# A change to a kernel

A Trainium2 kernel in raw Bass. Each change is traced through the code before it is run; then its result is given, and at the end why.

## The inputs

From the reference program:

~~~python
kernel_name = 'mk_conv_seq_d1_conv_nchw256_r4_8e952e'
~~~

The reference program's inputs, by name, type and shape:

~~~text
x: float32 [32, 64, 16, 16]
L0_conv_dw0_w: float32 [64, 1, 3, 3]
L0_conv_dw0_s: float32 [64]
L0_conv_dw0_b: float32 [64]
L0_conv_f0_w1: float32 [128, 64, 1, 1]
L0_conv_f0_s1: float32 [128]
L0_conv_f0_b1: float32 [128]
L0_conv_f0_w2: float32 [64, 128, 1, 1]
L0_conv_f0_s2: float32 [64]
L0_conv_f0_b2: float32 [64]
L0_conv_wq: float32 [64, 64]
L0_conv_wkv: float32 [128, 64]
L0_conv_pos: float32 [1, 49, 64]
L0_conv_scale_p: float32 [1, 1, 64]
L0_conv_dwc_w: float32 [16, 1, 5, 5]
L0_conv_dwc_b: float32 [16]
L0_conv_proj_w: float32 [64, 64]
L0_conv_proj_b: float32 [64]
L0_conv_dw1_w: float32 [64, 1, 3, 3]
L0_conv_dw1_s: float32 [64]
L0_conv_dw1_b: float32 [64]
L0_conv_f1_w1: float32 [128, 64, 1, 1]
L0_conv_f1_s1: float32 [128]
L0_conv_f1_b1: float32 [128]
L0_conv_f1_w2: float32 [64, 128, 1, 1]
L0_conv_f1_s2: float32 [64]
L0_conv_f1_b2: float32 [64]
~~~

## The kernel

This version passes the check below. Parts that the changes do not touch are left out, as marked.

~~~python
from contextlib import ExitStack
import numpy as np
import concourse.bass as bass
from concourse import mybir
F32 = mybir.dt.float32
ALU = mybir.AluOpType
ACT = mybir.ActivationFunctionType
AX_X = mybir.AxisListType.X
B, C, HW, HID = 32, 64, 16, 128
NH, HD, WR = 4, 16, 7
PX = HW * HW
NG = 8
GP = 2
GC = GP * PX
TOK = WR * HW
NT = 5
NS = 2 * NT - 1
TC = 2 * C
GAP = PX + HW
RING = 3
TILES = 4
EPS = 1e-6
CONSTS = [("ident", 128), ("mask_band", 128), ("mask_bot", 128), ("head_mask", NH),
          ("win_band", 3), ("win_bot", 6), ("pad_sum", 128), ("pad_bot", 128)]
FIRST = [("eye3", 32), ("dw0w", 6), ("dw0s", 2), ("dw0b", 1), ("dw1w", 6), ("dw1s", 2), ("dw1b", 1),
         ("f0b1", 1), ("f0b2", 1), ("f1b1", 1), ("f1b2", 1), ("dwcb", 1), ("projb", 1), ("scale", C), ("pos", C), ("mid", 3), ("mids", 1)]
WEIGHTS = [("w1_0", 128), ("f0s1", 128), ("w2_0", C), ("f0s2", C), ("wqk", 128), ("wv", C),
           ("postok", 2 * C), ("proj", 128), ("w1_1", 128), ("f1s1", 128), ("w2_1", C), ("f1s2", C)]
def columns(table):
    at, out = 0, {}
    for name, n in table:
        out[name] = (at, at + n)
        at += n
    return out, at
CCOL, CTOT = columns(CONSTS)
FCOL, FTOT = columns(FIRST)
WCOL, WTOT = columns(WEIGHTS)
def shape_constants():
    c = np.zeros((128, CTOT), np.float32)
    def put(name):
        a, b = CCOL[name]
        return c[:, a:b]
# ... lines 43 to 45 left out
    wx = np.minimum(tok % HW // WR, 2)
# ... lines 47 to 49 left out
    same = wx[:, None] == wx[None]
# ... lines 51 to 58 left out
    for row, padding in ((TOK, right), (0, below), (1, right | below)):
# ... lines 60 to 64 left out
def window_matrix(w):
    t = np.zeros((TOK, HD, TOK), w.dtype)
    for y_out in range(WR):
        for x_out in range(HW):
            for dy in range(5):
                for dx in range(5):
                    y_in, x_in = y_out + dy - 2, x_out + dx - 2
                    if 0 <= y_in < WR and 0 <= x_in < HW and min(x_in // WR, 2) == min(x_out // WR, 2):
                        t[y_in * HW + x_in, :, y_out * HW + x_out] = w[:, 0, dy, dx]
    return t
class Count:
    def __init__(self, sem):
        self.sem, self.n = sem, 0
    def mark(self, ins):
        ins.then_inc(self.sem, 1)
        self.n += 1
        return self.n
def window_block_kernel(nc, x, first, weights, consts, matrix, x3_out, out):
    x_v = x.rearrange("(g i) (e c) h w -> g c (i e) (h w)", i=2 * GP, e=2)
    out_v = out.rearrange("(g j a) c h w -> g (a c) j (h w)", j=GP, a=2)
    with ExitStack() as ctx:
        def sb(name, *shape, dt=F32):
            return ctx.enter_context(nc.sbuf_tensor(name, list(shape), dt))
        def sem(name):
            return ctx.enter_context(nc.semaphore(name))
        ps = ctx.enter_context(nc.psum_tensor("ps", [128, 8 * 512], F32))
        def bank(k, n=1):
            return ps[:, 512 * k:512 * (k + n)]
        P_DW, P_H, P_QKV, P_KS = 0, 1, 3, 6
# ... lines 94 to 96 left out
        def cc(name, p=128):
            a, b = CCOL[name]
            return cst[0:p, a:b]
        def ww(name, p=128):
            a, b = WCOL[name]
            return wts[0:p, a:b]
        def ff(name, p=128):
            a, b = FCOL[name]
            return fst[0:p, a:b]
        ident = cc("ident")
# ... lines 107 to 112 left out
        x2 = sb("x2", 128, NG, GC)
# ... lines 114 to 128 left out
        t3 = sb("t3", 128, 2, NS, TC)
# ... lines 130 to 132 left out
        kf = sb("kf", 128, NS, C)
        vband = sb("vband", 128, NG, 8, C)
        vbot = sb("vbot", 128, NG, C)
        vmb = sb("vmb", 128, 3, 8, C)
        vmt = sb("vmt", 128, 6, C)
        padk = sb("padk", 32, C)
        kv = sb("kv", 128, 18, C)
        den = sb("den", 128, 5, NS * NH)
        q2 = sb("q2", 128, NS, C)
        qt = sb("qt", 128, GP, PX)
        y = sb("y", 128, NG, GC)
        tband = sb("tband", TOK, HD, TOK)
        tbot = sb("tbot", 128, HD, 64)
        fmband = sb("fmband", TOK, NG * 8, C)
        fmbot = sb("fmbot", 128, NG, C)
# ... lines 148 to 158 left out
        qt_ps, qt_ready, y_ps, y_ready = sem("qt_ps"), sem("qt_ready"), sem("y_ps"), sem("y_ready")
        fm_ps, fm_ready = sem("fm_ps"), sem("fm_ready")
        tp_ps, ysum_ready, pj_ps = sem("tp_ps"), sem("ysum_ready"), sem("pj_ps")
        stored = sem("stored")
        exp_ready, ln_ready, pad_root, warmed = sem("exp_ready"), sem("ln_ready"), sem("pad_root"), sem("warmed")
        pads_ps, projc_read = sem("pads_ps"), sem("projc_read")
        abs_ready, u_ready, taps_ready, ffn_ready = sem("abs_ready"), sem("u_ready"), sem("taps_ready"), sem("ffn_ready")
        qk_ready, pad_ratio, pads_focused = sem("qk_ready"), sem("pad_ratio"), sem("pads_focused")
        x3_stored = sem("x3_stored")
        x3_back = [sem(f"x3_back{k}") for k in range(3)]
        dve_step, pads_taken = sem("dve_step"), sem("pads_taken")
        FM_SLOTS = {4: [0, 1, 2, 3, 4], 8: [5, 6, 7, 8, 9]}
        FM_BANK = [1, 2, 1, 2, 1, 1, 2, 1, 2, 1]
        FM_PARTS = [2, 0, 1, 3, 4, 0, 2, 3, 1, 4]
        LAST = NG + 1
        AHEAD = 2
        FM_FIRST = 5
        DW_BANK = [0, 3] + [0] * 10 + [5, 6, 7, 0]
        TAPPED = 12
        def chunk(c):
            return c // 5, FM_PARTS[c]
        def chunks_before(n):
            return sum(len(chunks) for slot, chunks in FM_SLOTS.items() if slot < n)
        def dw_bank(m):
            return bank(DW_BANK[m])
        def ffn_bank(m):
            return bank(DW_BANK[m] if m > 1 else 0)
        def qkv():
            return ps[:, 512 * P_QKV:512 * P_QKV + 256 * NS].rearrange("p (s n) -> p s n", s=NS)
        def turn_bank(g):
            return bank(1 if g < NG - 1 else 3)
        def project_bank(g):
            return bank(2 if g < NG - 1 else 4)
        def loads(m):
            return 48 * len(range(m % RING, m + 1, RING))
        block = ctx.enter_context(nc.Block())
        def taps_of(m, tile, dx):
            v = xr[:, m % RING, :, 0:PX]
            v = v.rearrange("p (j t) n -> p t j n", j=GP) if m < NG else v.rearrange("p (t j) n -> p t j n", j=GP)
            v = v[:, tile].rearrange("p j (h w) -> p j h w", w=HW)
            return v[:, :, :, max(dx, 0):HW + min(dx, 0)]
        @block.sync
        def _(eng):
            eng.dma_start(fst[:, :], first).then_inc(f_in, 16)
            def load(m):
                if m >= RING:
                    eng.wait_ge(dw_ps, m - RING + 1)
                at = xr[:, m % RING, :, :]
                eng.dma_start(at[32:64, :, 0:PX], x_v[m]).then_inc(xr_in[m % RING], 16)
                eng.dma_start(at[0:32, :, HW:PX], x_v[m][:, :, 0:PX - HW]).then_inc(xr_in[m % RING], 16)
                eng.dma_start(at[64:96, :, 0:PX - HW], x_v[m][:, :, HW:PX]).then_inc(xr_in[m % RING], 16)
            def bounce(g):
                eng.wait_ge(x3_ready, g + 1)
                eng.dma_start(x3_out[g], x3[:, g % 3, :, :].rearrange("p j n -> p (j n)")).then_inc(x3_stored, 16)
            def spread(g):
# ... lines 214 to 218 left out
                eng.wait_ge(dw_ps, m - RING + 1)
                at = xr[:, m % RING, :, :].rearrange("p (t j) n -> p t (j n)", j=GP)
                n = GP * GAP
                src = x3_out[g].rearrange("(t c) n -> c t n", c=32)
                eng.dma_start(at[32:64], src).then_inc(xr_in[m % RING], 16)
                eng.dma_start(at[0:32, :, HW:n], src[:, :, 0:n - HW]).then_inc(xr_in[m % RING], 16)
                eng.dma_start(at[64:96, :, 0:n - HW], src[:, :, HW:n]).then_inc(xr_in[m % RING], 16)
            def store(g):
                eng.wait_ge(res_ready, NG + g + 1)
                eng.dma_start(out_v[g], y[:, g, :].rearrange("p (j n) -> p j n", j=GP)).then_inc(stored, 16)
            half = WCOL["f0s2"][1]
            load(0)
# ... lines 231 to 250 left out
        def _(eng):
            eng.memset(x3[:, :, :, PX:GAP], 0.0).then_inc(zeroed, 1)
            eng.memset(kv[:, 0:4, :], 0.0).then_inc(zeroed, 1)
            eng.memset(tbot[:, :, :], 0.0).then_inc(t_zero, 1)
            eng.wait_ge(c_in, 16)
            def mask_band(g):
                eng.wait_ge(v_ready, 2 * (g + 1))
                if g >= 1:
                    eng.wait_ge(kv_ps, g)
                for w in range(3):
                    last = eng.tensor_scalar(vmb[:, w, :, :], vband[:, g, :, :], cc("win_band")[:, w:w + 1], 0.0,
                                             ALU.mult, ALU.add)
                last.then_inc(vm_ready, 1)
            def mask_bot(g):
                eng.wait_ge(v_ready, 2 * (g + 1))
                if g >= 1:
                    eng.wait_ge(kv_ps, g)
                for w in range(6):
                    last = eng.tensor_scalar(vmt[:, w, :], vbot[:, g, :], cc("win_bot")[:, w:w + 1], 0.0,
                                             ALU.mult, ALU.add)
                last.then_inc(vm_ready, 1)
# ... lines 272 to 275 left out
        def _(eng):
            def widened(m):
                s = m // NG
                eng.wait_ge(dw_ps, m + 1)
                if m >= 2:
                    eng.wait_ge(res_ready, m - 1)
                eng.activation(x1[:, m % 2, :], dw_bank(m), ACT.Identity, bias=ff(f"dw{s}b")).then_inc(x1_ready, 1)
            def hidden(m):
                s = m // NG
                for a in range(2):
                    eng.wait_ge(h_ps, 2 * m + a + 1)
                    if m >= 2 and a == 0:
                        eng.wait_ge(f_ps, m - 1)
                    eng.activation(hid[:, m % 2, a, :], bank(P_H + a), ACT.Relu,
                                   bias=ff(f"f{s}b1")).then_inc(h_ready, 1)
            def take_v(g):
                eng.wait_ge(kraw_ready, g + 1)
                eng.wait_ge(tq_ready, g + 1)
                src = qkv()[:, :, 2 * C:3 * C]
                eng.activation(vband[:, g, :, :].rearrange("p (t a) c -> p a t c", a=2),
                               src[:, 0:8, :].rearrange("p (a t) c -> p a t c", a=2), ACT.Copy).then_inc(v_ready, 1)
                eng.activation(vbot[:, g, :], src[:, 8, :], ACT.Copy).then_inc(v_ready, 1)
            def squares(g):
                eng.wait_ge(tq_ready, g + 1)
                eng.wait_ge(tk_ready, g + 1)
                if g >= 1:
                    eng.wait_ge(ratio_ready, g)
                eng.activation(sq[:, :, :], tqk[:, g % 2, :, :], ACT.Square).then_inc(sq_ready, 1)
            def sixth(g):
                eng.wait_ge(t3_ready, g + 1)
                if g >= 1:
                    eng.wait_ge(ratio_ready, g)
                eng.activation(s6[:, :, :], t3[:, g % 2, :, :], ACT.Square).then_inc(s6_ready, 1)
            def ratio(g):
                eng.wait_ge(ratio_ready, g + 1)
                eng.activation(foc[:, g % 2, :], nrm[:, 3, :], ACT.Sqrt).then_inc(foc_ready, 1)
            def take_qt(g):
                eng.wait_ge(qt_ps, g + 1)
                eng.activation(qt[:, :, :], bank(P_KS).rearrange("p (j n) -> p j n", j=GP), ACT.Copy).then_inc(qt_ready, 1)
            def take_kv(g):
                eng.wait_ge(kv_ps, g + 1)
                if g >= 1:
                    eng.wait_ge(y_ps, g)
                src = ps[:, 512 * P_QKV:512 * P_QKV + 1536].rearrange("p (k n) -> p k n", k=3)[:, :, 0:384]
                for h in range(NH):
                    last = eng.activation(kv[:, :, :].rearrange("p (k s) c -> p k (s c)", k=3)[:, :, h:384:NH],
                                          src[:, :, h:384:NH], ACT.Copy, scale=cc("head_mask")[:, h:h + 1])
                last.then_inc(kv_ready, 1)
            def take_y(g):
                eng.wait_ge(y_ps, g + 1)
                eng.activation(y[:, g, :], bank(0), ACT.Copy).then_inc(y_ready, 1)
            def take_fm(c):
                eng.wait_ge(fm_ps, c + 1)
                half, part = chunk(c)
                if part < 4:
                    src = bank(FM_BANK[c])[0:TOK].rearrange("p (d s h) -> p s d h", d=4, h=NH)
                    dst = fmband[:, 32 * half:32 * half + 32, 16 * part:16 * part + 16]
                else:
                    src = bank(FM_BANK[c])[:, 0:256].rearrange("p (d s h) -> p s d h", d=HD, h=NH)
                    dst = fmbot[:, 4 * half:4 * half + 4, :]
                eng.activation(dst.rearrange("p s (d h) -> p s d h", h=NH), src, ACT.Copy).then_inc(fm_ready, 1)
            eng.wait_ge(f_in, 16)
            eng.wait_ge(abs_ready, 1)
# ... lines 339 to 342 left out
            eng.dma_start(cst[:, :], consts).then_inc(c_in, 16)
            widened(0)
            hidden(0)
            eng.wait_ge(pad_ratio, 1)
            eng.activation(kpn[:, 2:3], kpn[:, 3:4], ACT.Sqrt).then_inc(pad_root, 1)
            widened(1)
            hidden(1)
            take_v(0)
            squares(0)
            widened(2)
            sixth(0)
            hidden(2)
            ratio(0)
            take_v(1)
            widened(3)
            squares(1)
            hidden(3)
            eng.wait_ge(c_in, 16)
            for n in range(2, LAST):
                g1, g2 = n - 1, n - 2
                if n > 2:
                    take_v(g1)
                    take_y(g2 - 1)
                    squares(g1)
                sixth(g1)
                take_kv(g2)
                widened(n + AHEAD)
                take_qt(g2)
                for k in FM_SLOTS.get(n, []):
                    take_fm(k)
                ratio(g1)
                hidden(n + AHEAD)
            take_y(NG - 2)
            take_kv(NG - 1)
            widened(LAST + AHEAD)
            def write_back(g):
                eng.wait_ge(x3_ready, g + 1)
                eng.dma_start(x3_out[g], x3[:, g % 3, :, :].rearrange("p j n -> p (j n)")).then_inc(x3_back[g - 5], 16)
            take_qt(NG - 1)
            write_back(5)
            take_y(NG - 1)
            write_back(6)
            hidden(LAST + AHEAD)
            write_back(7)
            for m in range(LAST + AHEAD + 1, 2 * NG):
                hidden(m)
        @block.tensor
        def _(eng):
            def conv(m):
                s = m // NG
                eng.wait_ge(xr_in[m % RING], loads(m))
                if m == 0:
                    eng.wait_ge(xr_zero, 2)
                elif 2 <= m < 12:
                    eng.wait_ge(res_ready, m)
                elif m == 12:
                    eng.wait_ge(kv_ready, NG)
                elif m == 13:
                    eng.wait_ge(qt_ready, NG)
                elif m == 14:
                    eng.wait_ge(prod_ready, NG)
                elif m == 15:
                    eng.wait_ge(res_ready, 12)
                if m >= TAPPED:
                    for dx, col, n in ((-1, 15, 1), (1, 0, 1), (-1, 1, 14), (1, 1, 14)):
                        for tile in range(TILES):
                            dst = dw_bank(m)[32 * tile:32 * tile + 32].rearrange("p (r w) -> p r w", w=HW)
                            src = xr[:, m % RING, :, 0:PX].rearrange("p (t j) n -> p t j n", j=GP)
                            src = src[:, tile].rearrange("p j (h w) -> p j h w", w=HW)
                            last = eng.matmul(dst[:, :, col:col + n], dwst[:, s, tile % 2, dx + 1, :],
                                              src[:, :, :, col + dx:col + dx + n],
                                              start=(n == 1 or dx == -1), stop=(n == 1 or dx == 1))
                    last.then_inc(dw_ps, 1)
                    return
                for dx in (0, -1, 1):
                    for tile in range(TILES):
                        dst = dw_bank(m)[32 * tile:32 * tile + 32].rearrange("p (r w) -> p r w", w=HW)
                        last = eng.matmul(dst[:, :, max(-dx, 0):HW - max(dx, 0)], dwst[:, s, tile % 2, dx + 1, :],
                                          taps_of(m, tile, dx), start=(dx == 0), stop=(dx == 1))
                last.then_inc(dw_ps, 1)
            def ffn1(m):
                s = m // NG
                eng.wait_ge(x1_ready, m + 1)
                if m >= 1:
                    eng.wait_ge(h_ready, 2 * m)
                n = m - AHEAD
                if m == 2:
                    eng.wait_ge(pads_taken, 1)
                if n >= min(FM_SLOTS):
                    eng.wait_ge(fm_ready, chunks_before(n + 1))
                if FM_FIRST <= n < LAST:
                    eng.wait_ge(x3_ready, n - FM_FIRST + 1)
                elif n == LAST:
                    eng.wait_ge(x3_ready, 7)
                for a in range(2):
                    p = slice(64 * a, 64 * a + 64)
                    eng.matmul(bank(P_H + a), w1t[p, s, :], x1[p, m % 2, :], start=True, stop=True).then_inc(h_ps, 1)
            def ffn2(m):
                s = m // NG
                for a in range(2):
                    eng.wait_ge(h_ready, 2 * m + a + 1)
                    if m == 1 and a == 0:
                        eng.wait_ge(res_ready, 1)
                    if 4 <= m < 12 and a == 0:
                        eng.wait_ge(y_ready, m - 3)
                    last = eng.matmul(ffn_bank(m)[64 * a:64 * a + 64], w2t[:, s, :], hid[:, m % 2, a, :], start=True, stop=True)
                last.then_inc(f_ps, 1)
            def project_qkv(g):
                project_front(g)
                project_back(g)
            def project_front(g):
                if g == 0:
                    eng.wait_ge(qk_ready, 1)
                    eng.wait_ge(x1_ready, 2)
                eng.wait_ge(res_ready, g + 1)
                if g == 1:
                    eng.wait_ge(kraw_ready, 1)
                    eng.wait_ge(tq_ready, 1)
                    eng.wait_ge(v_ready, 2)
                if g >= 2:
                    eng.wait_ge(kv_ready, g - 1)
                    eng.wait_ge(prod_ready, g - 1)
                    eng.wait_ge(qt_ready, g - 1)
                bands(g, (0, 1))
            def bands(g, ts):
                for t in ts:
                    at = PX * (t % 2) + TOK * (t // 2)
                    for a in range(2):
                        p = slice(64 * a, 64 * a + 64)
                        eng.matmul(qkv()[:, 4 * a + t, 0:3 * C], x2[p, g, at:at + 128],
                                   wqkv[p, :, :].rearrange("p s c -> p (s c)"), start=True, stop=True)
            def project_back(g):
                bands(g, (2, 3))
                for j in range(GP):
                    at = PX * j + PX - 32
                    for a in range(2):
                        p, b = slice(64 * a, 64 * a + 64), 32 * (2 * a + j)
                        last = eng.matmul(qkv()[b:b + 32, 8, 0:3 * C], x2[p, g, at:at + 32],
                                          wqkv[p, :, :].rearrange("p s c -> p (s c)"), start=True, stop=True)
                last.then_inc(qkv_ps, 1)
            def pad_sums():
                eng.wait_ge(c_in, 16)
                eng.wait_ge(pads_focused, 1)
                eng.wait_ge(h_ready, 3)
                eng.matmul(bank(P_H)[:, 447:448], ww("proj"), ff("dwcb"), start=True, stop=True)
                eng.matmul(bank(P_H)[:, 448:512], cc("pad_sum", 49), kpad[:, 5, :], start=True, stop=True).then_inc(pads_ps, 1)
            def key_value(g):
                eng.wait_ge(kf_ready, g + 1)
                eng.wait_ge(vm_ready, 2 * (g + 1))
                if g + 1 < NG:
                    eng.wait_ge(v_ready, 2 * (g + 2))
                for t in range(4):
                    b, j = divmod(t, 2)
                    for a in range(2):
                        o = 512 * (P_QKV + j) + 192 * b
                        eng.matmul(ps[64 * a:64 * a + 64, o:o + 192], kf[:, 4 * a + t, :],
                                   vmb[:, :, 2 * t + a, :], start=True, stop=True)
                for a in range(2):
                    p, o = slice(64 * a, 64 * a + 64), 512 * (P_QKV + 2)
                    last = eng.matmul(ps[p, o:o + 384], kf[p, 8, :], vmt[p, :, :], start=True, stop=True)
                last.then_inc(kv_ps, 1)
            def key_sum(g):
                eng.wait_ge(kf_ready, g + 1)
                eng.wait_ge(v_ready, 2 * min(g + 2, NG))
                o = 512 * P_KS
                eng.matmul(ps[:, o:o + 512], cc("mask_band"), kf[:, 0:8, :].rearrange("p s c -> p (s c)"), start=True, stop=True)
                eng.matmul(ps[:, o + 512:o + 576], cc("mask_bot"), kf[:, 8, :], start=True, stop=False)
                eng.matmul(ps[:, o + 512:o + 576], cc("pad_bot", 32), padk[:, :], start=False, stop=True).then_inc(ks_ps, 1)
            def turn_q(g):
                eng.wait_ge(q2_ready, g + 1)
                eng.wait_ge(v_ready, 2 * min(g + 2, NG))
                v = bank(P_KS).rearrange("p (j n) -> p j n", j=GP)
                for a in range(2):
                    p = slice(64 * a, 64 * a + 64)
                    eng.matmul(v[p, :, PX - 32:PX], q2[p, 8, :], ident[p, p], start=True, stop=True)
                for t in range(4):
                    b, j = divmod(t, 2)
                    last = eng.transpose(v[:, j, TOK * b:TOK * b + TOK], q2[0:TOK, 2 * t:2 * t + 2, :].rearrange("p s c -> p (s c)"), cc("ident", TOK)[:, 0:TOK])
                last.then_inc(qt_ps, 1)
            def attend(g):
                eng.wait_ge(kv_ready, g + 1)
                eng.wait_ge(qt_ready, g + 1)
                eng.wait_ge(x1_ready, g + 2 * AHEAD + 1)
                for j in range(GP):
                    for wy in range(3):
                        for wx in range(3):
                            slot = (6 * j + 3 * wy + wx if wy < 2 else 12 + 3 * j + wx)
                            ry, rx = slice(WR * wy, min(WR * wy + WR, HW)), slice(WR * wx, min(WR * wx + WR, HW))
                            for a in range(2):
                                p = slice(64 * a, 64 * a + 64)
                                src = qt[p, j, :].rearrange("p (h w) -> p h w", w=HW)[:, ry, rx]
                                dst = ps[p, PX * j:PX * j + PX]
                                dst = dst.rearrange("p (h w) -> p h w", w=HW)[:, ry, rx]
                                last = eng.matmul(dst, kv[p, slot, :], src, start=True, stop=True)
                last.then_inc(y_ps, 1)
            def window_conv(c):
                half, part = chunk(c)
                if c == 0:
                    eng.wait_ge(t_in, 80)
                same = [k for k in range(c) if FM_BANK[k] == FM_BANK[c]]
                if same:
                    eng.wait_ge(fm_ready, same[-1] + 1)
                eng.wait_ge(v_ready, 8 * (half + 1))
                eng.wait_ge(h_ready, 2 * (4 * half + 4 + AHEAD))
                if half == 1:
                    eng.wait_ge(x3_ready, 4)
                gs = slice(4 * half, 4 * half + 4)
                out_ps = bank(FM_BANK[c])
                if part < 4:
                    for d in range(4):
                        dc = 4 * part + d
                        last = eng.matmul(out_ps[0:TOK, 128 * d:128 * d + 128], tband[:, dc, :],
                                          vband[0:TOK, gs, :, NH * dc:NH * dc + NH].rearrange("p g s h -> p (g s) h"),
                                          start=True, stop=True)
                else:
                    for dc in range(HD):
                        for p in (slice(0, 64), slice(64, 128)):
                            last = eng.matmul(out_ps[p, 16 * dc:16 * dc + 16], tbot[p, dc, :],
                                              vbot[p, gs, NH * dc:NH * dc + NH], start=True, stop=True)
                last.then_inc(fm_ps, 1)
            def turn_fm(g):
                if g < 4:
                    eng.wait_ge(fm_ready, chunks_before(g + FM_FIRST))
                    eng.wait_ge(h_ready, 2 * (g + FM_FIRST + AHEAD))
                elif g == NG - 1:
                    eng.wait_ge(kv_ready, NG)
                else:
                    eng.wait_ge(fm_ready, 10)
                    eng.wait_ge(h_ready, 22)
                if g >= 1:
                    eng.wait_ge(ysum_ready, g)
                v = turn_bank(g).rearrange("p (j n) -> p j n", j=GP)
                for a in range(2):
                    p = slice(64 * a, 64 * a + 64)
                    eng.matmul(v[p, :, PX - 32:PX], fmbot[p, g, :], ident[p, p], start=True, stop=True)
                for t in range(4):
                    b, j = divmod(t, 2)
                    s = 8 * g + 2 * t
                    last = eng.transpose(v[:, j, TOK * b:TOK * b + TOK],
                                         fmband[:, s:s + 2, :].rearrange("p s c -> p (s c)"), cc("ident", TOK)[:, 0:TOK])
                last.then_inc(tp_ps, 1)
            def project_out(g):
                eng.wait_ge(ysum_ready, g + 1)
                if g >= 1:
                    eng.wait_ge(x3_ready, g)
                eng.matmul(project_bank(g), ww("proj"), y[:, g, :],
                           start=True, stop=True).then_inc(pj_ps, 1)
            eng.wait_ge(zeroed, 2)
            zeros = kv[:, 0:4, :].rearrange("p s c -> p (s c)")
            for k in range(7):
                last = eng.matmul(bank(P_H + 1)[:, 0:256], zeros[:, 0:128], zeros[:, 0:256], start=True, stop=True)
            last.then_inc(warmed, 1)
            eng.wait_ge(taps_ready, 1)
            conv(0)
            eng.wait_ge(ffn_ready, 1)
            ffn1(0)
            conv(1)
            ffn2(0)
            ffn1(1)
            eng.wait_ge(w2_in, 16)
            project_front(0)
            pad_sums()
            ffn2(1)
            project_back(0)
            conv(2)
            ffn1(2)
            project_front(1)
            ffn2(2)
            project_back(1)
            conv(3)
            ffn1(3)
            for n in range(2, LAST):
                g1, g2, c = n - 1, n - 2, n - FM_FIRST
                if n > 2:
                    project_qkv(g1)
                    attend(g2 - 1)
                if 0 <= c:
                    turn_fm(c)
                key_sum(g2)
                ffn2(n + AHEAD - 1)
                key_value(g2)
                conv(n + AHEAD)
                if 0 <= c:
                    project_out(c)
                turn_q(g2)
                for k in FM_SLOTS.get(n, []):
                    window_conv(k)
                ffn1(n + AHEAD)
            attend(6)
            key_sum(7)
            ffn2(10)
            turn_fm(4)
            key_value(7)
            project_out(4)
            conv(11)
            turn_fm(5)
            turn_q(7)
            project_out(5)
            turn_fm(6)
            attend(7)
            project_out(6)
            turn_fm(7)
            ffn1(11)
            conv(12)
            project_out(7)
            ffn2(11)
            ffn1(12)
            for m in range(12, 2 * NG - 1):
                conv(m + 1)
                ffn2(m)
                ffn1(m + 1)
            ffn2(2 * NG - 1)
        @block.vector
        def _(eng):
            step = Count(dve_step)
            def link(ins):
                eng.wait_ge(dve_step, step.mark(ins))
            def spread_taps(s):
                link(eng.tensor_tensor(dwr[:, s, :, :], ff(f"dw{s}w", 96).rearrange("p (e x) -> p e x", e=2),
                                       ff(f"dw{s}s", 96).unsqueeze(2).broadcast_to([96, 2, 3]), ALU.mult))
                link(eng.tensor_scalar(dwr[32:64, s, :, 1], dwr[32:64, s, :, 1], 1.0, None, ALU.add))
                return eng.tensor_tensor(dwst[:, s, :, :, :].rearrange("p e x c -> p (e x) c"),
                                         ff("eye3", 96).unsqueeze(1).broadcast_to([96, 6, 32]),
                                         dwr[:, s, :, :].rearrange("p e x -> p (e x)").unsqueeze(2).broadcast_to([96, 6, 32]),
                                         ALU.mult)
            def residual(m):
                s, g = divmod(m, NG)
                eng.wait_ge(f_ps, m + 1)
                eng.wait_ge(x1_ready, m + 1)
                dst = x2[:, g, :] if s == 0 else y[:, g, :]
                eng.scalar_tensor_tensor(dst, ffn_bank(m), ff(f"f{s}b2"), x1[:, m % 2, :], ALU.add, ALU.add)\
                   .then_inc(res_ready, 1)
            def q_t(g):
                eng.wait_ge(qkv_ps, g + 1)
                if g >= 2:
                    eng.wait_ge(t3_ready, g - 1)
                eng.scalar_tensor_tensor(tqk[:, g % 2, :, 0:C], qkv()[:, :, 0:C], 0.0,
                                         etile[:, :].unsqueeze(1).broadcast_to([128, NS, C]), ALU.max, ALU.add)\
                   .then_inc(tq_ready, 1)
            def k_raw(g):
                eng.wait_ge(qkv_ps, g + 1)
                if g >= 1:
                    eng.wait_ge(tk_ready, g)
                eng.tensor_tensor(kraw[:, :, :], qkv()[:, :, C:TC], pose[:, :, :], ALU.add).then_inc(kraw_ready, 1)
            def k_t(g):
                eng.wait_ge(kraw_ready, g + 1)
                if g >= 2:
                    eng.wait_ge(t3_ready, g - 1)
                    eng.wait_ge(sq_ready, g - 1)
                eng.scalar_tensor_tensor(tqk[:, g % 2, :, C:TC], kraw[:, :, :], 0.0,
                                         etile[:, :].unsqueeze(1).broadcast_to([128, NS, C]), ALU.max, ALU.add)\
                   .then_inc(tk_ready, 1)
            def cubes(g):
                eng.wait_ge(sq_ready, g + 1)
                eng.wait_ge(tk_ready, g + 1)
                eng.tensor_tensor(t3[:, g % 2, :, :], sq[:, :, :], tqk[:, g % 2, :, :], ALU.mult).then_inc(t3_ready, 1)
            def norm2(g):
                eng.wait_ge(sq_ready, g + 1)
                step.mark(eng.tensor_reduce(nrm[:, 0, :], sq[:, :, :].rearrange("p s (k c) -> p (s k) c", c=C), AX_X, ALU.add))
            def norm6(g):
                eng.wait_ge(s6_ready, g + 1)
                link(eng.tensor_reduce(nrm[:, 1, :], s6[:, :, :].rearrange("p s (k c) -> p (s k) c", c=C), AX_X, ALU.add))
                link(eng.reciprocal(nrm[:, 2, :], nrm[:, 1, :]))
                eng.tensor_tensor(nrm[:, 3, :], nrm[:, 0, :], nrm[:, 2, :], ALU.mult).then_inc(ratio_ready, 1)
            def ratio_of(g, qk, n):
                f = foc[:, g % 2, :].rearrange("p (s k) -> p s k", k=2)[:, :, qk]
                return f.unsqueeze(2).broadcast_to([128, NS, n])
            def k_focus(g):
                eng.wait_ge(foc_ready, g + 1)
                if g >= 1:
                    eng.wait_ge(kv_ps, g)
                f = ratio_of(g, 1, C)
                for p, slots in ((slice(0, TOK), slice(0, 8)), (slice(0, 128), slice(8, 9))):
                    last = eng.tensor_tensor(kf[p, slots, :], t3[p, g % 2, slots, C:TC], f[p, slots], ALU.mult)
                last.then_inc(kf_ready, 1)
            def q_dot(g):
                eng.wait_ge(ks_ps, g + 1)
                o = 512 * P_KS
                eng.tensor_tensor(q2[:, :, :], ps[:, o:o + NS * C].rearrange("p (s c) -> p s c", s=NS),
                                  t3[:, g % 2, :, 0:C], ALU.mult).then_inc(prod_ready, 1)
            def q_sum(g):
                eng.wait_ge(prod_ready, g + 1)
                step.mark(eng.tensor_reduce(den[:, 0, :], q2[:, :, :].rearrange("p s (h c) -> p (s h) c", c=HD), AX_X, ALU.add))
                step.sum = step.n
            def q_scale(g):
                eng.wait_ge(dve_step, step.sum)
                fq = ratio_of(g, 0, NH)
                def by_head(k):
                    return den[:, k, :].rearrange("p (s h) -> p s h", s=NS)
                link(eng.tensor_tensor(by_head(1), by_head(0), fq, ALU.mult))
                link(eng.tensor_scalar(den[:, 2, :], den[:, 1, :], EPS, None, ALU.add))
                link(eng.reciprocal(den[:, 3, :], den[:, 2, :]))
                step.mark(eng.tensor_tensor(by_head(4), by_head(3), fq, ALU.mult))
                step.den = step.n
            def q_final(g):
                eng.wait_ge(dve_step, step.den)
                if g >= 1:
                    eng.wait_ge(qt_ps, g)
                r = den[:, 4, :].unsqueeze(2).broadcast_to([128, NS * NH, HD])
                for a in range(2):
                    eng.tensor_tensor(q2[:, a:8:2, :].rearrange("p s (h c) -> p s h c", c=HD),
                                      t3[:, g % 2, 4 * a:4 * a + 4, 0:C].rearrange("p s (h c) -> p s h c", c=HD),
                                      r[:, 16 * a:16 * a + 16, :].rearrange("p (s h) c -> p s h c", h=NH), ALU.mult)
                eng.tensor_tensor(q2[:, 8, :].rearrange("p (h c) -> p h c", c=HD),
                                  t3[:, g % 2, 8, 0:C].rearrange("p (h c) -> p h c", c=HD), r[:, 32:36, :], ALU.mult)\
                   .then_inc(q2_ready, 1)
            def add_fm(g):
                eng.wait_ge(tp_ps, g + 1)
                eng.wait_ge(y_ready, g + 1)
                eng.tensor_tensor(y[:, g, :], y[:, g, :], turn_bank(g), ALU.add).then_inc(ysum_ready, 1)
            def attended(g):
                m = NG + g
                eng.wait_ge(pj_ps, g + 1)
                if g == 0:
                    eng.wait_ge(zeroed, 1)
                elif g >= 3:
                    eng.wait_ge(x3_stored, 16 * (g - 2))
                eng.scalar_tensor_tensor(x3[:, g % 3, :, 0:PX], project_bank(g).rearrange("p (j n) -> p j n", j=GP),
                                         projc[:, 0:1], x2[:, g, :].rearrange("p (j n) -> p j n", j=GP),
                                         ALU.add, ALU.add).then_inc(x3_ready, 1)
            def tap_middle(g):
                src = x3[:, g % 3, :, 0:PX]
                dst = part[:, g % 2, :].rearrange("p (j n) -> p j n", j=GP)
                link(eng.tensor_scalar(dst, src, mid[:, 1:2], ff("dw1b"), ALU.mult, ALU.add))
                link(eng.scalar_tensor_tensor(dst[:, :, HW:PX], src[:, :, 0:PX - HW], mid[:, 0:1], dst[:, :, HW:PX],
                                              ALU.mult, ALU.add))
                step.mark(eng.scalar_tensor_tensor(dst[:, :, 0:PX - HW], src[:, :, HW:PX], mid[:, 2:3], dst[:, :, 0:PX - HW],
                                                   ALU.mult, ALU.add))
                step.part = step.n
            def summed(m):
                eng.wait_ge(dw_ps, m + 1)
                eng.wait_ge(dve_step, step.part)
                eng.tensor_tensor(x1[:, m % 2, :], dw_bank(m), part[:, m % 2, :], ALU.add).then_inc(x1_ready, 1)
            eng.memset(xr[0:32, :, :, 0:HW], 0.0).then_inc(xr_zero, 1)
            eng.memset(xr[64:96, :, :, PX - HW:PX], 0.0).then_inc(xr_zero, 1)
            def scale_ffn(s):
                eng.tensor_tensor(w1t[:, s, :], ww(f"w1_{s}"), ww(f"f{s}s1"), ALU.mult)
                eng.tensor_tensor(w2t[:, s, :], ww(f"w2_{s}"), ww(f"f{s}s2"), ALU.mult).then_inc(ffn_ready, 1)
            eng.wait_ge(f_in, 16)
            spread_taps(0).then_inc(taps_ready, 1)
# ... lines 783 to 828 left out
            eng.tensor_tensor(projc[:, :], bank(P_H)[:, 447:448], ff("projb"), ALU.add).then_inc(projc_read, 1)
            eng.tensor_copy(kf[96:128, 0:8, :], bank(P_H)[96:128, 448:512].unsqueeze(1).broadcast_to([32, 8, C]))
            eng.tensor_copy(padk[:, :], bank(P_H)[0:32, 448:512]).then_inc(pads_taken, 1)
            cubes(0)
# ... lines 833 to 840 left out
            for n in range(2, LAST):
                g1, g2, c = n - 1, n - 2, n - FM_FIRST
                if n > 2:
                    k_raw(g1)
                    q_t(g1)
                    k_t(g1)
                if n == 3:
                    spread_taps(1).then_inc(taps_ready, 1)
                    link(eng.tensor_scalar(mid[:, :], ff("mid"), ff("mids"), None, ALU.mult))
                    link(eng.tensor_scalar(mid[:, 1:2], mid[:, 1:2], 1.0, None, ALU.add))
                    scale_ffn(1)
                q_dot(g2)
                cubes(g1)
                residual(n + AHEAD - 1)
                q_sum(g2)
                if 0 <= c:
                    add_fm(c)
                q_scale(g2)
                q_final(g2)
                if 0 <= c:
                    attended(c)
                norm2(g1)
                norm6(g1)
                k_focus(g1)
            q_dot(7)
            q_sum(7)
            residual(10)
            add_fm(4)
            q_scale(7)
            attended(4)
            q_final(7)
            add_fm(5)
            attended(5)
            add_fm(6)
            tap_middle(4)
            attended(6)
            add_fm(7)
            summed(12)
            attended(7)
            residual(11)
            tap_middle(5)
            summed(13)
            residual(12)
            tap_middle(6)
            summed(14)
            residual(13)
            tap_middle(7)
            summed(15)
            residual(14)
            residual(15)
def kernel(**inputs):
    import concourse.bacc as bacc
    from concourse.bass_utils import run_bass_kernel_spmd
    f = {k.replace("L0_conv_", ""): np.ascontiguousarray(v) for k, v in inputs.items()}
    dt = f["x"].dtype
    consts, tokens = shape_constants()
    order = np.arange(C).reshape(NH, HD).T.ravel()
    w, first = np.zeros((128, WTOT), dt), np.zeros((128, FTOT), dt)
    def put(name, value, times=1):
        a, b = WCOL[name] if name in WCOL else FCOL[name]
        value = value.reshape(value.shape[0], -1)
        for k in range(times):
            n = value.shape[0]
            (w if name in WCOL else first)[n * k:n * k + n, a:a + value.shape[1]] = value
# ... lines 905 to 925 left out
    proj = np.zeros((2, C, 2, C), dt)
# ... lines 927 to 931 left out
    aps = [nc.dram_tensor(n, a.shape, mybir.dt.from_np(a.dtype), kind="ExternalInput").ap() for n, a in arrays.items()]
    out = nc.dram_tensor("out", f["x"].shape, F32, kind="ExternalOutput").ap()
    x3_out = nc.dram_tensor("x3_out", (NG, 128, GP * GAP), F32, kind="Internal").ap()
# ... lines 935 to 938 left out
~~~

## The check

Each version is built for the chip and then run in the instruction-level simulator with its race detector on. The run must end, and the outputs must be finite and agree with the reference within bounds. A version can fail by a data race, a semaphore race, a deadlock, NaN or inf, wrong values, a read of memory that it has not written, or a refusal by the build. The simulator fills memory that was never written with NaN and refuses most reads of bytes that still belong to an earlier tile.

## Change 1, to the kernel above

~~~diff
--- before.py
+++ after.py
@@ -179,6 +179,8 @@
             return c // 5, FM_PARTS[c]
         def chunks_before(n):
             return sum(len(chunks) for slot, chunks in FM_SLOTS.items() if slot < n)
+        def rows(side):
+            return slice(64 * side, 64 * side + 64)
         def dw_bank(m):
             return bank(DW_BANK[m])
         def ffn_bank(m):
@@ -372,17 +374,17 @@
                     take_fm(k)
                 ratio(g1)
                 hidden(n + AHEAD)
-            take_y(NG - 2)
-            take_kv(NG - 1)
-            widened(LAST + AHEAD)
             def write_back(g):
                 eng.wait_ge(x3_ready, g + 1)
                 eng.dma_start(x3_out[g], x3[:, g % 3, :, :].rearrange("p j n -> p (j n)")).then_inc(x3_back[g - 5], 16)
+            take_y(NG - 2)
+            write_back(5)
+            take_kv(NG - 1)
+            write_back(6)
+            widened(LAST + AHEAD)
             take_qt(NG - 1)
-            write_back(5)
+            hidden(LAST + AHEAD)
             take_y(NG - 1)
-            write_back(6)
-            hidden(LAST + AHEAD)
             write_back(7)
             for m in range(LAST + AHEAD + 1, 2 * NG):
                 hidden(m)
@@ -469,14 +471,14 @@
                     at = PX * (t % 2) + TOK * (t // 2)
                     for a in range(2):
                         p = slice(64 * a, 64 * a + 64)
-                        eng.matmul(qkv()[:, 4 * a + t, 0:3 * C], x2[p, g, at:at + 128],
+                        eng.matmul(qkv()[:, 4 * (a ^ t % 2) + t, 0:3 * C], x2[p, g, at:at + 128],
                                    wqkv[p, :, :].rearrange("p s c -> p (s c)"), start=True, stop=True)
             def project_back(g):
                 bands(g, (2, 3))
                 for j in range(GP):
                     at = PX * j + PX - 32
                     for a in range(2):
-                        p, b = slice(64 * a, 64 * a + 64), 32 * (2 * a + j)
+                        p, b = slice(64 * a, 64 * a + 64), 32 * (2 * (a ^ j) + j)
                         last = eng.matmul(qkv()[b:b + 32, 8, 0:3 * C], x2[p, g, at:at + 32],
                                           wqkv[p, :, :].rearrange("p s c -> p (s c)"), start=True, stop=True)
                 last.then_inc(qkv_ps, 1)
@@ -493,13 +495,15 @@
                     eng.wait_ge(v_ready, 2 * (g + 2))
                 for t in range(4):
                     b, j = divmod(t, 2)
-                    for a in range(2):
+                    for side in range(2):
                         o = 512 * (P_QKV + j) + 192 * b
-                        eng.matmul(ps[64 * a:64 * a + 64, o:o + 192], kf[:, 4 * a + t, :],
-                                   vmb[:, :, 2 * t + a, :], start=True, stop=True)
-                for a in range(2):
-                    p, o = slice(64 * a, 64 * a + 64), 512 * (P_QKV + 2)
-                    last = eng.matmul(ps[p, o:o + 384], kf[p, 8, :], vmt[p, :, :], start=True, stop=True)
+                        eng.matmul(ps[rows(side ^ j), o:o + 192], kf[:, 4 * side + t, :],
+                                   vmb[:, :, 2 * t + side, :], start=True, stop=True)
+                for j in range(GP):
+                    o = 512 * (P_QKV + 2) + 192 * j
+                    for side in range(2):
+                        last = eng.matmul(ps[rows(side ^ j), o:o + 192], kf[rows(side), 8, :],
+                                          vmt[rows(side), 3 * j:3 * j + 3, :], start=True, stop=True)
                 last.then_inc(kv_ps, 1)
             def key_sum(g):
                 eng.wait_ge(kf_ready, g + 1)
@@ -512,9 +516,11 @@
                 eng.wait_ge(q2_ready, g + 1)
                 eng.wait_ge(v_ready, 2 * min(g + 2, NG))
                 v = bank(P_KS).rearrange("p (j n) -> p j n", j=GP)
-                for a in range(2):
-                    p = slice(64 * a, 64 * a + 64)
-                    eng.matmul(v[p, :, PX - 32:PX], q2[p, 8, :], ident[p, p], start=True, stop=True)
+                for j in range(GP):
+                    for side in range(2):
+                        o = 64 * side + 32 * j
+                        eng.matmul(v[rows(side ^ j), j, PX - 32:PX], q2[rows(side), 8, :], ident[rows(side), o:o + 32],
+                                   start=True, stop=True)
                 for t in range(4):
                     b, j = divmod(t, 2)
                     last = eng.transpose(v[:, j, TOK * b:TOK * b + TOK], q2[0:TOK, 2 * t:2 * t + 2, :].rearrange("p s c -> p (s c)"), cc("ident", TOK)[:, 0:TOK])
@@ -523,17 +529,16 @@
                 eng.wait_ge(kv_ready, g + 1)
                 eng.wait_ge(qt_ready, g + 1)
                 eng.wait_ge(x1_ready, g + 2 * AHEAD + 1)
-                for j in range(GP):
-                    for wy in range(3):
-                        for wx in range(3):
+                for wy in range(3):
+                    for wx in range(3):
+                        ry, rx = slice(WR * wy, min(WR * wy + WR, HW)), slice(WR * wx, min(WR * wx + WR, HW))
+                        for j in range(GP):
                             slot = (6 * j + 3 * wy + wx if wy < 2 else 12 + 3 * j + wx)
-                            ry, rx = slice(WR * wy, min(WR * wy + WR, HW)), slice(WR * wx, min(WR * wx + WR, HW))
                             for a in range(2):
-                                p = slice(64 * a, 64 * a + 64)
-                                src = qt[p, j, :].rearrange("p (h w) -> p h w", w=HW)[:, ry, rx]
-                                dst = ps[p, PX * j:PX * j + PX]
+                                src = qt[rows(a), j, :].rearrange("p (h w) -> p h w", w=HW)[:, ry, rx]
+                                dst = ps[rows(a ^ j), PX * j:PX * j + PX]
                                 dst = dst.rearrange("p (h w) -> p h w", w=HW)[:, ry, rx]
-                                last = eng.matmul(dst, kv[p, slot, :], src, start=True, stop=True)
+                                last = eng.matmul(dst, kv[rows(a), slot, :], src, start=True, stop=True)
                 last.then_inc(y_ps, 1)
             def window_conv(c):
                 half, part = chunk(c)
@@ -585,8 +590,12 @@
                 eng.wait_ge(ysum_ready, g + 1)
                 if g >= 1:
                     eng.wait_ge(x3_ready, g)
-                eng.matmul(project_bank(g), ww("proj"), y[:, g, :],
-                           start=True, stop=True).then_inc(pj_ps, 1)
+                for j in range(GP):
+                    at = slice(PX * j, PX * j + PX)
+                    for side in range(2):
+                        last = eng.matmul(project_bank(g)[rows(side ^ j), at], ww("proj")[rows(side), rows(side)],
+                                          y[rows(side), g, at], start=True, stop=True)
+                last.then_inc(pj_ps, 1)
             eng.wait_ge(zeroed, 2)
             zeros = kv[:, 0:4, :].rearrange("p s c -> p (s c)")
             for k in range(7):
@@ -629,20 +638,20 @@
                     window_conv(k)
                 ffn1(n + AHEAD)
             attend(6)
+            turn_fm(4)
             key_sum(7)
+            project_out(4)
+            turn_fm(5)
             ffn2(10)
-            turn_fm(4)
-            key_value(7)
-            project_out(4)
-            conv(11)
-            turn_fm(5)
-            turn_q(7)
             project_out(5)
             turn_fm(6)
+            key_value(7)
+            project_out(6)
+            conv(11)
+            turn_q(7)
+            ffn1(11)
+            turn_fm(7)
             attend(7)
-            project_out(6)
-            turn_fm(7)
-            ffn1(11)
             conv(12)
             project_out(7)
             ffn2(11)
@@ -739,10 +748,13 @@
                 if g >= 1:
                     eng.wait_ge(qt_ps, g)
                 r = den[:, 4, :].unsqueeze(2).broadcast_to([128, NS * NH, HD])
-                for a in range(2):
-                    eng.tensor_tensor(q2[:, a:8:2, :].rearrange("p s (h c) -> p s h c", c=HD),
-                                      t3[:, g % 2, 4 * a:4 * a + 4, 0:C].rearrange("p s (h c) -> p s h c", c=HD),
-                                      r[:, 16 * a:16 * a + 16, :].rearrange("p (s h) c -> p s h c", h=NH), ALU.mult)
+                by_slot = r.rearrange("p (s h) c -> p s h c", h=NH)
+                for side in range(2):
+                    for j in range(GP):
+                        at, to = 4 * side + j, 2 * j + (side ^ j)
+                        eng.tensor_tensor(q2[:, to:to + 5:4, :].rearrange("p s (h c) -> p s h c", c=HD),
+                                          t3[:, g % 2, at:at + 3:2, 0:C].rearrange("p s (h c) -> p s h c", c=HD),
+                                          by_slot[:, at:at + 3:2], ALU.mult)
                 eng.tensor_tensor(q2[:, 8, :].rearrange("p (h c) -> p h c", c=HD),
                                   t3[:, g % 2, 8, 0:C].rearrange("p (h c) -> p h c", c=HD), r[:, 32:36, :], ALU.mult)\
                    .then_inc(q2_ready, 1)
@@ -862,18 +874,18 @@
                 norm2(g1)
                 norm6(g1)
                 k_focus(g1)
+            add_fm(4)
             q_dot(7)
             q_sum(7)
+            attended(4)
+            add_fm(5)
             residual(10)
-            add_fm(4)
             q_scale(7)
-            attended(4)
+            attended(5)
             q_final(7)
-            add_fm(5)
-            attended(5)
             add_fm(6)
+            attended(6)
             tap_middle(4)
-            attended(6)
             add_fm(7)
             summed(12)
             attended(7)
~~~

### Trace

1. The hunks, in order.
- H1: adds `rows(side)`, a 64-partition slice.
- H2, ScalarE tail: the order becomes `take_y(6)`, `write_back(5)`, `take_kv(7)`, `write_back(6)`, `widened(11)`, `take_qt(7)`, `hidden(11)`, `take_y(7)`, `write_back(7)`. Touches, among others, x3_ready, x3_back, kv_ready, x1_ready, qt_ready, h_ready, y_ready.
- H3, `bands` and `project_back`: qkv slot `4 * (a ^ t % 2) + t`, bottom partition `32 * (2 * (a ^ j) + j)`, banks 3 to 7.
- H4, `key_value`: output rows `side ^ j` in banks 3 and 4; the bottom becomes four 192-column matmuls in bank 5.
- H5, `turn_q`: four matmuls into bank 6.
- H6, `attend`: loops reordered, destination rows `a ^ j` in bank 0.
- H7, `project_out`: four 64×64 matmuls into bank 2 or 4.
- H8: TensorE tail reordered.
- H9, `q_final`: four writes of q2 with new slot indices.
- H10: VectorE tail reordered.

2. Counters when the three loops end (n = 8): x3_ready 4 (`attended(0..3)`), ysum_ready 4, tp_ps 4, pj_ps 4, y_ps 6, y_ready 6, kv_ps 7, kv_ready 7, qt_ps 7, qt_ready 7, x1_ready 11 (`widened(10)`), h_ready 22, fm_ready 10, res_ready 10, prod_ready 7, kf_ready 8, f_ps 10, dw_ps 11.

3. Question: does the new tail close a cycle? Running it by hand:
- PE `attend(6)` needs kv_ready 7, qt_ready 7, x1_ready 11: met, y_ps 7. ACT `take_y(6)` gives y_ready 7.
- ACT `write_back(5)` blocks on `x3_ready >= 6`.
- PE `turn_fm(4)` needs fm_ready 10, h_ready 22, ysum_ready 4: met, tp_ps 5. DVE `add_fm(4)` gives ysum_ready 5.
- PE `key_sum(7)` needs kf_ready 8, v_ready 16: met. DVE `q_dot(7)` gives prod_ready 8, then `q_sum(7)`.
- PE `project_out(4)` gives pj_ps 5. DVE `attended(4)` needs `x3_stored >= 32`, which follows `bounce(1)` after x3_ready 2; x3_ready 5.
- PE `turn_fm(5)` gives tp_ps 6; `add_fm(5)` gives ysum_ready 6.
- PE `ffn2(10)` needs h_ready 22 and `y_ready >= 7`: met, f_ps 11. `residual(10)` gives res_ready 11.
- PE `project_out(5)` needs ysum_ready 6, x3_ready 5. `attended(5)` needs x3_stored 48; x3_ready 6. ACT is released.
- PE `turn_fm(6)`, then `key_value(7)`: kv_ps 8. ACT `take_kv(7)` gives kv_ready 8, then blocks on `x3_ready >= 7`.
- DVE `q_final(7)`, `add_fm(6)` (tp_ps 7, y_ready 7): ysum_ready 7. PE `project_out(6)`; `attended(6)` needs x3_stored 64; x3_ready 7.
- PE `conv(11)` needs res_ready 11 and the ring load from `spread(3)`, whose printed wait is dw_ps 9. ACT `widened(11)` gives x1_ready 12.
- PE `turn_q(7)`, `ffn1(11)` (x1_ready 12, h_ready 22, n = 9 so x3_ready 7), `turn_fm(7)` (kv_ready 8, ysum_ready 7), `attend(7)` (qt_ready 8 from `take_qt(7)`, x1_ready 12). ACT `hidden(11)`, `take_y(7)`; DVE `add_fm(7)`, `summed(12)`, `attended(7)`, `residual(11)`.
No cycle forms among the printed waits. The SP queue order (lines 231 to 250) and the head of `spread` are left out.

4. Question: bank 0 in the tail. Writers in PE order, up to `ffn2(11)`: `attend(6)`, `ffn2(10)`, `conv(11)`, `attend(7)`, `ffn2(11)`. `ffn2(10)` waits y_ready 7; `conv(11)` waits res_ready 11; `attend(7)` waits x1_ready 12; `ffn2(11)` waits `y_ready, m - 3` = 8. Each reader has finished before the next write.

5. Banks 1 and 2. `turn_fm(4)` waits h_ready 22 and fm_ready 10, which also covers `project_out(4)` behind it. Later turns wait ysum_ready, later projections x3_ready. `ffn1(11)` waits x3_ready 7, so `add_fm(6)` and `attended(6)` are complete.

6. Banks 3 to 5. `key_value(7)` overwrites what `take_kv(6)` read; `attend(6)` waited kv_ready 7 earlier on PE. `turn_fm(7)` (bank 3) waits kv_ready 8, and `project_out(7)` (bank 4) follows it. `take_kv(7)` writes kv after `y_ps >= 7`.

7. Bank 6. `key_sum(7)` follows the qt_ready 7 wait of `attend(6)`. `turn_q(7)` waits q2_ready 8, raised by `q_final(7)` after the step chain from `q_dot(7)`. `q_dot(7)` writes q2 after ks_ps 8, behind `turn_q(6)` on PE. These close.

8. x1 slot 1: `widened(11)` waits res_ready 10 and dw_ps 12, which follows `ffn1(9)`. Slot 0: `summed(12)` follows `residual(10)` and dw_ps 13. x3 slot 1: `attended(7)` waits x3_stored 80; `tap_middle(4)` now follows `attended(6)`, reads slot 1, written by `attended(4)`, and DVE has since waited on pj_ps 6, which PE raised after x3_ready 5. Ordered.

9. Index check. `a ^ t % 2` is `a ^ (t % 2)`: slots t=0: 0,4; t=1: 5,1; t=2: 2,6; t=3: 7,3. All eight are written, slot = 4·side + t with side = a ^ j. `key_value` puts image a's kv on rows `side ^ j` = a. `q_final`: side 0, j 0: to 0 → slots 0,4 from 0,2; side 0, j 1: to 3 → 3,7 from 1,3; side 1, j 0: to 1 → 1,5 from 4,6; side 1, j 1: to 2 → `2:7:4` = 2,6 from 5,7. q2 slot is 2t + a, so qt rows are a. For to = 3 the slice is `3:8:4`, inside NS = 9; `at = 5` gives `5:8:2`. `attend` writes rows `a ^ j` = side. `vband` slot 2t + side, so `turn_fm` yields rows = side, matching y. `project_out` maps side back to a, matching x2. `proj` is built as `(2, C, 2, C)`; its filling is left out. The layout is consistent.

10. Question: do two row tiles write one bank × quadrant? The Trainium skill page "PSUM — Partial Sum Buffer" states that different row tiles may not access one bank at once, that software must synchronise them, and that two such writes into one bank × quadrant raise a collision. A row tile comes from the start partition of the operands. In the passing code each bank half has one row tile: `attend` pairs operand rows p with output rows p. `bands` alternates row tiles over slots 4a + t, banks 3 + slot//2; after the change t=0 writes bank 3 from rows 0 (slot 0), t=1 writes bank 3 from rows 64 (slot 1, a=1), all 128 partitions, disjoint columns.
- First trip, `project_front(0)`, `bands(0, (0, 1))`: (row 0, slot 0, bank 3), (row 64, slot 4, bank 5), (row 0, slot 5, bank 5), (row 64, slot 1, bank 3). The second and third matmuls are neighbours, use different row tiles, and write bank 5 in all four quadrants, with no wait between them. Before the change bank 5 (slots 4,5) took only rows 64, bank 3 only rows 0.
- The skill page "TensorE: Matmul & The Clock Gate" states that matmuls on distinct row groups run concurrently, a few ns apart, so program order does not keep them apart.

11. The same pattern elsewhere. `key_value` bottom: (j0, side1) writes bank 5 partitions 64-127 from rows 64; (j1, side0) next writes partitions 64-127 from rows 0. `turn_q` in bank 6, `attend` in bank 0 (j0 a1, then j1 a0 → rows 1) and `project_out` in bank 2 repeat it. `project_back` bottom uses quadrants 0, 2, 3, 1, one each, which is clean.

12. Weighing. No deadlock or index fault shows in the printed lines. The unsynchronised writes from different row tiles into one bank × quadrant occur on every schedule, first in `bands` for g = 0 on bank 5. The forecast is a PSUM bank conflict, reported as a data race; a refusal at build or a pass ranks lower.

Verdict before the run: it fails with a data race (chance of passing: 30 in 100).

### Result

The version failed with a data race.

~~~text
PsumBankConflict: PSUM bank conflict (core 0): PE WRITE(ps) and the earlier PE WRITE(ps) both use PSUM bank 5, partitions 0-31, and nothing orders them: the earlier instruction is PE instruction #39 and engine PE is only synchronized with PE instructions through #35. PSUM collision: two Tensor Engine matmuls from different row tiles (stationary operands at SBUF partitions 64 and 0, tiling mode 64x128) write the same PSUM bank quadrant (partitions 0-127 and 0-127) without ordering. The PE array runs different row tiles of one tiling mode concurrently; on trn2 this is NRT error 1004 (PSUM_COLLISION) at 4 or more fp32 columns per matmul and silently wrong sums at 1-2 columns.
Prior Instruction I-651 :  PE Matmult out=[dt.float32@ps_set+2560:[[4096, 128], [1, 192]]] in=[dt.float32@wqkv_set+12288:[[192, 64], [1, 192]], dt.float32@x2_set+262144:[[4096, 64], [1, 128]]] start_tensor_calc=True stop_tensor_calc=True tile_size=(64, 128) tile_position=(64, 0) 
Current Instruction I-652 :  PE Matmult out=[dt.float32@ps_set+2816:[[4096, 128], [1, 192]]] in=[dt.float32@wqkv_set:[[192, 64], [1, 192]], dt.float32@x2_set+256:[[4096, 64], [1, 128]]] start_tensor_calc=True stop_tensor_calc=True tile_size=(64, 128) tile_position=(0, 0) 
~~~

## Trying a fix

Steps 10 and 11 found this fault: I-651 is the t=0, a=1 matmul into slot 4 and I-652 the t=1, a=0 matmul into slot 5, both bank 5. A repair must supply PE completion waits between crossed pairs in `bands`, `key_value`, `turn_q`, `attend` and `project_out`.

~~~diff
--- before.py
+++ after.py
@@ -168,4 +168,5 @@
         x3_back = [sem(f"x3_back{k}") for k in range(3)]
         dve_step, pads_taken = sem("dve_step"), sem("pads_taken")
+        pe_step = sem("pe_step")
         FM_SLOTS = {4: [0, 1, 2, 3, 4], 8: [5, 6, 7, 8, 9]}
         FM_BANK = [1, 2, 1, 2, 1, 1, 2, 1, 2, 1]
@@ -391,4 +392,7 @@
         @block.tensor
         def _(eng):
+            pe_count = Count(pe_step)
+            def settle(ins):
+                eng.wait_ge(pe_step, pe_count.mark(ins))
             def conv(m):
                 s = m // NG
@@ -472,6 +476,8 @@
                     for a in range(2):
                         p = slice(64 * a, 64 * a + 64)
-                        eng.matmul(qkv()[:, 4 * (a ^ t % 2) + t, 0:3 * C], x2[p, g, at:at + 128],
-                                   wqkv[p, :, :].rearrange("p s c -> p (s c)"), start=True, stop=True)
+                        last = eng.matmul(qkv()[:, 4 * (a ^ t % 2) + t, 0:3 * C], x2[p, g, at:at + 128],
+                                          wqkv[p, :, :].rearrange("p s c -> p (s c)"), start=True, stop=True)
+                    if t % 2 == 0:
+                        settle(last)
             def project_back(g):
                 bands(g, (2, 3))
@@ -505,4 +511,6 @@
                         last = eng.matmul(ps[rows(side ^ j), o:o + 192], kf[rows(side), 8, :],
                                           vmt[rows(side), 3 * j:3 * j + 3, :], start=True, stop=True)
+                    if j == 0:
+                        settle(last)
                 last.then_inc(kv_ps, 1)
             def key_sum(g):
@@ -520,6 +528,8 @@
                     for side in range(2):
                         o = 64 * side + 32 * j
-                        eng.matmul(v[rows(side ^ j), j, PX - 32:PX], q2[rows(side), 8, :], ident[rows(side), o:o + 32],
-                                   start=True, stop=True)
+                        last = eng.matmul(v[rows(side ^ j), j, PX - 32:PX], q2[rows(side), 8, :],
+                                          ident[rows(side), o:o + 32], start=True, stop=True)
+                    if j == 0:
+                        settle(last)
                 for t in range(4):
                     b, j = divmod(t, 2)
@@ -530,8 +540,8 @@
                 eng.wait_ge(qt_ready, g + 1)
                 eng.wait_ge(x1_ready, g + 2 * AHEAD + 1)
-                for wy in range(3):
-                    for wx in range(3):
-                        ry, rx = slice(WR * wy, min(WR * wy + WR, HW)), slice(WR * wx, min(WR * wx + WR, HW))
-                        for j in range(GP):
+                for j in range(GP):
+                    for wy in range(3):
+                        for wx in range(3):
+                            ry, rx = slice(WR * wy, min(WR * wy + WR, HW)), slice(WR * wx, min(WR * wx + WR, HW))
                             slot = (6 * j + 3 * wy + wx if wy < 2 else 12 + 3 * j + wx)
                             for a in range(2):
@@ -540,4 +550,6 @@
                                 dst = dst.rearrange("p (h w) -> p h w", w=HW)[:, ry, rx]
                                 last = eng.matmul(dst, kv[rows(a), slot, :], src, start=True, stop=True)
+                    if j == 0:
+                        settle(last)
                 last.then_inc(y_ps, 1)
             def window_conv(c):
@@ -596,4 +608,6 @@
                         last = eng.matmul(project_bank(g)[rows(side ^ j), at], ww("proj")[rows(side), rows(side)],
                                           y[rows(side), g, at], start=True, stop=True)
+                    if j == 0:
+                        settle(last)
                 last.then_inc(pj_ps, 1)
             eng.wait_ge(zeroed, 2)
~~~

Each `settle` waits for the completion of the pair before the row tiles cross, so bank 5 in `bands` and its four sister places are ordered. `attend` runs j outermost and needs one such wait. Only earlier matmuls without another increment are marked, so no wait can block itself and no other count changes. The risks are one more semaphore, a hidden fault in the reordered tail, whose SP lines are not printed, and an index error in a left-out filling. A pass is likelier. Chance of passing: 80 in 100.

The patched version passed the check.

The pass bears out that `settle` orders the crossed pairs in `bands`, the conflict reported; the waits in `key_value`, `turn_q`, `attend` and `project_out` were not tested singly, and the patched version was not run on a chip. It cures the fault. It gives up overlap between the two row-tile pairings of each bank, and in `attend` the change's order with j inside wy and wx. The printed lines show no further place to mend. The try said that a repair must supply waits; that is too strict, since outputs in separate banks or quadrants would also keep two row tiles apart.

## Why change 1 failed

The rule comes from the message and the Trainium skill page "PSUM — Partial Sum Buffer": two TensorE writes from different row tiles of one tiling mode into one bank × quadrant can collide when nothing orders them, even at disjoint columns. Before the change the index `4 * a + t` protected `bands`: banks 3 and 4 took a=0 only, banks 5 and 6 a=1 only. A chip would be harmed: these matmuls are wide enough for error 1004.

The trace in hindsight. Step 10 decided it.

One sentence there is false: "In the passing code each bank half has one row tile". In `turn_q`, partitions 64-127 of bank 6 take a matmul from rows 64, then transposes from `q2[0:TOK]`; the message restricts the rule to one tiling mode. Bank 5 is another case: partitions 0-63 take `bands` from rows 64 and the bottom of `key_value` from rows 0, and there the waits between the two order them.

The result settles step 12's doubt: the build accepted the kernel and the simulator reported the conflict. Step 11's pairs recount correctly, but no run showed them colliding, since the simulator stopped earlier and the patched version orders them all.

Step 3's "dw_ps 9" rested on the left-out `m` of `spread`, and whether the whole tail is free of a cycle rested on the left-out SP order too. Step 9's "consistent" layout rested on the left-out `proj` and `win_bot`. The pass of the patched version, which keeps the crossed layout and the reordered tails, bears out the layout and the absence of a cycle in the simulator; it does not show the value of `m`.

To carry over. When a change alters the PSUM slot, output partitions, operand rows, order or waits of matmuls whose operands start at different partitions (0 and 64 here), list bank, quadrants and row tile for each matmul. Two row tiles of one tiling mode in one bank × quadrant need an ordering wait or an explicit drain between them, or else separate banks or quadrants, even at disjoint columns.
